# A change to a kernel

A Trainium2 kernel in raw Bass. Each change is traced through the code before it is run; then its result is given, and at the end why.

## The inputs

The reference program's inputs, by name, type and shape:

~~~text
x: float32 [1354, 256]
adj: float32 [1354, 1354]
L0_gnn_W_sa: float32 [256, 256]
L0_gnn_a_sa: float32 [1, 512]
L0_gnn_W_gcnb: float32 [256, 256]
L0_gnn_b_gcnb: float32 [256]
L0_gnn_Wa: float32 [1, 512]
L0_gnn_ba: float32 [1]
L0_gnn_Wb: float32 [1, 512]
L0_gnn_bb: float32 [1]
L0_ffn_gate_w: float32 [256, 16]
L0_ffn_routing_bias: float32 [16]
L0_ffn_w1: float32 [16, 256, 1365]
L0_ffn_w2: float32 [16, 256, 1365]
L0_ffn_w3: float32 [16, 1365, 256]
L0_ffn_sw1: float32 [256, 1365]
L0_ffn_sw2: float32 [256, 1365]
L0_ffn_sw3: float32 [1365, 256]
~~~

## The kernel

This version passes the check below. Parts that the changes do not touch are left out, as marked.

~~~python
from contextlib import ExitStack
import concourse.bass as bass
from concourse import mybir
F32 = mybir.dt.float32
F32R = mybir.dt.float32r
U32 = mybir.dt.uint32
I32 = mybir.dt.int32
ALU = mybir.AluOpType
ACT = mybir.ActivationFunctionType
AX = mybir.AxisListType
P = 128
EPS = 1e-5
# ... lines 13 to 18 left out
def graph_attention_and_routed_experts(nc, x, adjT, w_sa, w_saT, w_gcn, a_cols, attn_cols,
                                       attn_bias, gcn_bias, gate_w, routing_bias, w_ffn, hidden, out):
    NTOK, D = out.shape
    NT = x.shape[0] // P
    NPAD = NT * P
    LAST = NTOK - (NT - 1) * P
    KD = D // P
    NE = gate_w.shape[1]
    NEXP = NE + 1
    CHUNKS = hidden_chunks(hidden)
    NC = len(CHUNKS)
    PIECES = [2 * KD * w + D for w in CHUNKS]
    WCOLS = sum(PIECES)
    AT = [sum(PIECES[:j]) for j in range(NC)]
    LOW_DVE = list(range(0, NC, 4))
    LOW_POOL = [j for j in range(NC) if j % 4]
    EVEN, ODD = (NC + 1) // 2, NC // 2
    WIDE = 3
    SHARED = [WIDE] * (NT // WIDE) + ([NT % WIDE] if NT % WIDE else [])
    NSH = len(SHARED)
    BLOCK = WIDE * P
# ... lines 40 to 44 left out
    XS_TILES = MAX_ROUTED + WIDE
    MAXB = NT
    PW = D + 1 + NE
# ... lines 48 to 56 stand in the diff
    sums = nc.dram_tensor("token_sums", [NPAD + P, D], F32, kind="Internal").ap()
    with ExitStack() as ctx:
        def sem(name):
            return ctx.enter_context(nc.semaphore(name))
        def sb(name, shape, dt=F32):
            return ctx.enter_context(nc.sbuf_tensor(name, shape, dt))
        xres = sb("xres", [P, NT, D])
        xn = sb("xn", [P, NT, PW])
        ident = sb("ident", [P, P])
# ... lines 66 to 68 left out
        gatew = sb("gatew", [P, KD, NE])
# ... lines 70 to 102 left out
        stats = sb("stats", [P, NT, 6])
        mv = sb("mv", [P, NT, 2])
        rstd = sb("rstd", [P, NT])
# ... lines 106 to 112 left out
        node = gsb("node", [P, NT, D + 1])
# ... lines 114 to 116 left out
        xT2 = gsb("xT2", [P, 3, KD, P])
# ... lines 118 to 120 left out
        att = gsb("att", [P, NT, 2])
        rows = ExitStack()
        def rsb(name, shape, dt=F32):
            return rows.enter_context(nc.sbuf_tensor(name, shape, dt))
        xnTh = rsb("xnTh", [P, KD, NPAD], F32R)
        xnTl = rsb("xnTl", [P, KD, NPAD], F32R)
# ... lines 127 to 129 left out
        cv = rsb("cv", [P, KD, 6])
        wsT = rsb("wsT", [P, KD, D])
        ac = rsb("ac", [P, KD, 2])
        srep = rsb("srep", [P, 2, P])
        rows.close()
        e_sb = gsb("e_sb", [P, NT, NPAD])
# ... lines 136 to 143 left out
        xg = esb("xg", [P, WIDE, PW])
        xTf = esb("xTf", [P, KD, BLOCK])
        xTh = esb("xTh", [P, KD, BLOCK], F32R)
        xTl = esb("xTl", [P, KD, BLOCK], F32R)
        hid = esb("hid", [P, 2, BLOCK])
        hh = esb("hh", [P, 2, BLOCK], F32R)
        hl = esb("hl", [P, 2, BLOCK], F32R)
        ysb = esb("ysb", [P, WIDE, D])
        meta = esb("meta", [P, WIDE, PW - D])
        dest = esb("dest", [P, WIDE], U32)
        wcol = esb("wcol", [P, WIDE])
# ... lines 155 to 161 stand in the diff
        xn1_ready, xnT_psum, xnTh_ready, xnT_ready = (
            sem("xn1_ready"), sem("xnT_psum"), sem("xnTh_ready"), sem("xnT_ready"))
        u_psum, u_ready, cwh_ready, cw_ready = sem("u_psum"), sem("u_ready"), sem("cwh_ready"), sem("cw_ready")
        node_psum, node_act, node_dve = sem("node_psum"), sem("node_act"), sem("node_dve")
        srep_ready, srow_psum, srow_ready = sem("srep_ready"), sem("srow_psum"), sem("srow_ready")
        score_v, score_w, score_e, e_ready = sem("score_v"), sem("score_w"), sem("score_e"), sem("e_ready")
        xb_psum, xb_ready = sem("xb_psum"), sem("xb_ready")
        att_sum, att_ready = sem("att_sum"), sem("att_ready")
        xa_psum, z_ready, gn_ready = sem("xa_psum"), sem("z_ready"), sem("gn_ready")
        xn2_ready, xT2_psum, xT2_ready = sem("xn2_ready"), sem("xT2_psum"), sem("xT2_ready")
        gate_psum, gate_read, chosen_ready, pos_psum = (
            sem("gate_psum"), sem("gate_read"), sem("chosen_ready"), sem("pos_psum"))
        counts_ready, slots_ready = sem("counts_ready"), sem("slots_ready")
        gshift, gexp_ready = sem("gshift"), sem("gexp_ready")
        adj_free = sem("adj_free")
        rows_filled = sem("rows_filled")
        stage_in = [sem(f"stage_in{i}") for i in range(STAGE)]
        high_dve, high_act, low_dve, low_pool = sem("high_dve"), sem("high_act"), sem("low_dve"), sem("low_pool")
        x_loaded, xT_psum, xTf_ready, xTh_ready, xT_ready = (
            sem("x_loaded"), sem("xT_psum"), sem("xTf_ready"), sem("xTh_ready"), sem("xT_ready"))
        gate_done, up_done, silu_done, h_done = sem("gate_done"), sem("up_done"), sem("silu_done"), sem("h_done")
        hh_ready, hl_ready, down_done = sem("hh_ready"), sem("hl_ready"), sem("down_done")
        meta_read, meta_ready, pos_read = sem("meta_read"), sem("meta_ready"), sem("pos_read")
        y_taken, y_stored, out_stored = sem("y_taken"), sem("y_stored"), sem("out_stored")
# ... lines 186 to 191 stand in the diff
        def low_wait_before(eng, e, j):
            done, mine = (low_pool, LOW_POOL) if j % 4 else (low_dve, LOW_DVE)
            eng.wait_ge(done, (e - 1) * len(mine) + (mine.index(j) + 1))
# ... lines 195 to 199 left out
        def stage_wait(eng, e, j):
            uses = len(range(j % STAGE, NC, STAGE))
            eng.wait_ge(stage_in[j % STAGE], e * (16 * uses) + 16 * (j // STAGE + 1))
        def piece(buf, j):
            return buf[:, AT[j]:AT[j] + PIECES[j]]
        def raw(j):
# ... lines 206 to 211 stand in the diff
        def load_words(eng, name):
            word = [eng.alloc_register(f"{name}_word{i}") for i in range(WORDS)]
            for i, w in enumerate(word):
                eng.reg_load(w, words_i[0:1, i:i + 1])
            regs = (word, *(eng.alloc_register(f"{name}_{what}") for what in ("odd", "more", "more_now")))
            take_digit(eng, regs)
            return regs
        def take_digit(eng, regs):
# ... lines 220 to 224 left out
            for i, w in enumerate(word):
# ... lines 226 to 229 left out
        def go_on(eng, regs):
            _, _, more_next, more_now = regs
# ... lines 232 to 234 left out
            return eng.snap(regs[1], min_val=0, max_val=1) > 0
        def blocks_more(eng, regs):
            return eng.snap(regs[3], min_val=0, max_val=MAXB // 2)
# ... lines 238 to 244 stand in the diff
            sp.dma_start(ac[:, :, :], a_cols.rearrange("(k p) n -> p k n", p=P)).then_inc(par_in, 16)
            sp.dma_start(cv[:, :, 0:4], attn_cols.rearrange("(k p) n -> p k n", p=P)).then_inc(par_in, 16)
            sp.dma_start(gatew[:, :, :], gate_w.rearrange("(k p) n -> p k n", p=P)).then_inc(par_in, 16)
            sp.dma_start(adj_sb[:, :, :], adjT.rearrange("(n p) i -> p n i", p=P)).then_inc(adj_in, 16)
            sp.dma_start(gbias[:, :], gcn_bias.partition_broadcast(P)).then_inc(late_in, 16)
            sp.dma_start(abias[:, :], attn_bias.partition_broadcast(P)).then_inc(late_in, 16)
            sp.dma_start(rbias[:, :], routing_bias.partition_broadcast(P)).then_inc(late_in, 16)
            sp.wait_ge(numbers, 9 + PER_WORD)
            for r, n in FILLS:
                sp.dma_start(xs[r * P:(r + n) * P, :].rearrange("(q p) d -> p q d", p=P),
                             fill[:, :].unsqueeze(1).to_broadcast([P, n, PW])).then_inc(rows_filled, 16)
            sp.dma_start(sums[NPAD:NPAD + P, :], fill[:, 0:D]).then_inc(y_stored, 16)
            sp.wait_ge(rows_filled, 16 * len(FILLS))
            sp.wait_ge(y_stored, 16)
            sp.wait_ge(adj_free, 1)
            def load_expert(e):
                for j in range(NC):
                    if j >= STAGE:
                        low_wait(sp, e, j - STAGE)
                    elif not (isinstance(e, int) and e == 0):
                        low_wait_before(sp, e, before(j, STAGE))
                    src = w_ffn[e, :, AT[j]:AT[j] + PIECES[j]] if isinstance(e, int) else \
                        w_ffn[bass.ds(e, 1), :, AT[j]:AT[j] + PIECES[j]].rearrange("e p n -> (e p) n")
                    sp.dma_start(raw(j), src).then_inc(stage_in[j % STAGE], 16)
# ... lines 269 to 272 left out
            sp.wait_ge(counts_ready, 1)
# ... lines 274 to 276 left out
            sp.wait_ge(rows_moved, all_added)
# ... lines 278 to 280 left out
            sp.wait_ge(out_stored, 16)
        @block.gpsimd
        def _(pool):
            pool.memset(ident[:, :], 0.0).then_inc(const_set, 1)
# ... lines 285 to 299 left out
            pool.tensor_copy(xn[:, :, D], iota_n[:, :]).then_inc(numbers, 1)
# ... lines 301 to 309 left out
            def split_low(e, p, j):
                high_wait(pool, e, j)
                pool.tensor_tensor(piece(WL[p], j), raw(j), piece(WH[p], j).bitcast(F32),
                                   ALU.subtract).then_inc(low_pool, 1)
# ... lines 314 to 317 left out
            for n in range(NT):
                r = LAST if n == NT - 1 else P
                for k in range(TOPK):
                    pool.indirect_dma_start(
                        out=xs[:, :], out_offset=bass.IndirectOffsetOnAxis(ap=slot_i[0:r, k, n:n + 1], axis=0),
                        in_=xn[0:r, n, :], in_offset=None).then_inc(rows_moved, 16)
# ... lines 324 to 329 left out
            def add_rows(size):
                for t in range(size):
# ... lines 332 to 335 left out
                    pool.indirect_dma_start(
                        out=sums[:, :], out_offset=bass.IndirectOffsetOnAxis(ap=dest[:, t:t + 1], axis=0),
# ... lines 338 to 356 left out
                expert(q * 2 + 1, 0)
                expert(q * 2 + 2, 1)
            expert(NEXP - 2, 0)
# ... lines 360 to 373 stand in the diff
                act.wait_ge(srow_psum, cdiv(c + w, P))
                act.activation(srow[:, c:c + w], ps[b][:, 0:w], ACT.Copy).then_inc(srow_ready, 1)
            for n in range(NT):
                act.wait_ge(node_psum, n + 1)
                act.activation(node[:, n, 0:D], ps[3 + n % 2][:, 0:D], ACT.Copy)
                act.activation(node_adj[:, n, 0:D], ps[3 + n % 2][:, D:2 * D], ACT.Copy).then_inc(node_act, 1)
# ... lines 380 to 382 left out
            act.wait_ge(srow_ready, 3)
            act.wait_ge(node_dve, NT)
            def score(n):
                act.activation(e_sb[:, n, :], srow[:, :], ACT.Identity, bias=scol[:, n, 3:4]).then_inc(score_v, 1)
            score(0)
            for n in range(NT):
# ... lines 389 to 391 left out
                act.activation(e_sb[:, n, :], e_sb[:, n, :], ACT.Exp, scale=-1.0).then_inc(score_e, 1)
                act.wait_ge(xb_psum, n + 1)
                act.activation(xb[:, n, :], ps[3 + n % 2][:, 0:D + 2], ACT.Copy).then_inc(xb_ready, 1)
# ... lines 395 to 415 stand in the diff
                    act.activation(xTf[:, :, 0:2 * P], ps[X_BANK][:, :].rearrange("p (k t) -> p k t", k=KD),
                                   ACT.Copy).then_inc(xTf_ready, 1)
                else:
                    act.activation(xTf[:, :, 2 * P:BLOCK], ps[X_BANK][:, 0:KD * P].rearrange("p (k t) -> p k t", k=KD),
# ... lines 420 to 425 stand in the diff
                act.dma_start(sums[first_row:first_row + size * P, :].rearrange("(q p) d -> p q d", p=P),
                              ysb[:, 0:size, :]).then_inc(y_stored, 16)
            def compute(g, t, size, prep, first=False, rows_next=True, regs=None):
                if rows_next:
# ... lines 430 to 432 left out
                    load_rows(t + size)
                n = size * P
                def high(c):
                    act.wait_ge(h_done, g * NC + (c + 1))
                    if c >= 2:
                        act.wait_ge(down_done, g * NC + (c - 1))
                    elif not first:
                        act.wait_ge(down_done, g * NC)
                    r = CHUNKS[c]
                    act.activation(hh[0:r, c % 2, 0:n], hid[0:r, c % 2, 0:n], ACT.Copy).then_inc(hh_ready, 1)
                for c in range(NC):
                    if c == 2 and isinstance(g, int) and g:
                        store_own(g - 1)
                    act.wait_ge(gate_done, g * NC + (c + 1))
                    if c >= 2:
                        act.wait_ge(hl_ready, g * NC + (c - 1))
                    elif not first:
                        act.wait_ge(hl_ready, g * NC)
                    r = CHUNKS[c]
                    act.activation(hid[0:r, c % 2, 0:n], ps[A_BANK[c % 2]][0:r, 0:n], ACT.Silu).then_inc(silu_done, 1)
# ... lines 453 to 456 left out
                    for j in pieces_at(c, prep):
                        if j % 2:
                            split_high(prep[0], prep[1], j)
                    take_x = TAKE_X_FIRST if first else TAKE_X
                    if first and c == 4:
                        act.wait_ge(gshift, 1)
                        act.activation(top[:, :, 0:TOPK], top[:, :, 0:TOPK], ACT.Exp).then_inc(gexp_ready, 1)
                    if c == take_x[0]:
                        act.wait_ge(xT_ready, g * KD + KD)
                        take_xT(g + 1, 0)
                    if c == take_x[1]:
                        take_xT(g + 1, 1)
                act.wait_ge(up_done, g * NC + NC)
                act.wait_ge(xTf_ready, g * 2 + 4)
                high_xT(0)
# ... lines 472 to 482 stand in the diff
                compute(g, NT - size, size, (1, 1) if g == NSH - 2 else None, first=g == 0,
                        rows_next=g == NSH - 1)
            store_own(NSH - 1)
# ... lines 486 to 513 left out
        def _(dve):
            steps = [0]
            def link(ins):
# ... lines 517 to 545 stand in the diff
                dve.tensor_copy(scol[:, n, :], ps[5 + n % 2][:, 2:6]).then_inc(node_dve, 1)
                dve.wait_ge(node_dve, n + 1)
                if n >= 2:
                    dve.wait_ge(srow_psum, n - 1)
                dve.tensor_copy(srep[:, n % 2, :], scol[:, n, 2:3].to_broadcast([P, P])).then_inc(srep_ready, 1)
            dve.wait_ge(adj_in, 16)
            def mask(n):
                dve.wait_ge(score_e, n + 1)
                dve.scalar_tensor_tensor(out=e_sb[:, n, :], in0=adj_sb[:, n, :], scalar=0.0, in1=e_sb[:, n, :],
                                         op0=ALU.not_equal, op1=ALU.mult).then_inc(e_ready, 1)
            for n in range(NT):
                dve.wait_ge(score_v, n + 1)
                dve.scalar_tensor_tensor(out=e_sb[:, n, :], in0=e_sb[:, n, :], scalar=0.01, in1=e_sb[:, n, :],
                                         op0=ALU.mult, op1=ALU.max).then_inc(score_w, 1)
# ... lines 560 to 564 left out
            dve.wait_ge(late_in, 48)
            link(dve.tensor_tensor(att[:, :, :], xb[:, :, D:D + 2], scol[:, :, 0:2], ALU.add))
            dve.tensor_tensor(att[:, :, :], att[:, :, :], abias[:, :].unsqueeze(1).to_broadcast([P, NT, 2]),
                              ALU.add).then_inc(att_sum, 1)
            link(dve.tensor_tensor(xb[:, :, 0:D], xb[:, :, 0:D], gbias[:, :].unsqueeze(1).to_broadcast([P, NT, D]),
                                   ALU.add))
            dve.wait_ge(att_ready, 1)
            link(dve.tensor_tensor(xb[:, :, 0:D], xb[:, :, 0:D], att[:, :, 1:2].to_broadcast([P, NT, D]), ALU.mult))
            def mix(n):
                pa = ps[n % 3]
                dve.wait_ge(xa_psum, n + 1)
                link(dve.tensor_scalar(small[:, n, 0:1], pa[:, D:D + 1], ATTN_EPS, None, ALU.add))
                link(dve.reciprocal(small[:, n, 1:2], small[:, n, 0:1]))
                link(dve.tensor_tensor(small[:, n, 2:3], small[:, n, 1:2], att[:, n, 0:1], ALU.mult))
                dve.scalar_tensor_tensor(out=z[:, n % 2, :], in0=pa[:, 0:D], scalar=small[:, n, 2:3],
                                         in1=xb[:, n, 0:D], op0=ALU.mult, op1=ALU.add).then_inc(z_ready, 1)
            def add_graph(n):
                dve.wait_ge(gn_ready, n + 1)
                link(dve.tensor_tensor(xres[:, n, :], xres[:, n, :], z[:, n % 2, :], ALU.add))
                link(dve.bn_stats(stats[:, n, :], xres[:, n, :]))
                link(dve.bn_aggr(mv[:, n, :], stats[:, n, :]))
                last = dve.tensor_scalar(rstd[:, n:n + 1], mv[:, n, 1:2], EPS, None, ALU.add)
                if n in GROUP_ENDS:
                    last.then_inc(var_ready, 1)
            def norm(n):
                firsts = [a for a, _ in GROUPS]
                if n in firsts:
                    q = firsts.index(n)
                    dve.wait_ge(std_ready, 2 + q)
                    part = slice(*GROUPS[q])
                    link(dve.reciprocal(rstd[:, part], rstd[:, part]))
# ... lines 596 to 620 stand in the diff
                    dve.tensor_copy(piece(WH[p], j), raw(j)).then_inc(high_dve, 1)
                if j % 4 == 0:
# ... lines 623 to 632 stand in the diff
                for t in ROUTE.get(i - 1, ()):
# ... lines 634 to 645 stand in the diff
                for n in LATE:
                    route(n)
                dve.wait_ge(numbers, 9 + PER_WORD)
                dve.wait_ge(masks, 3)
                link(dve.tensor_copy(top_f[:, :, :], top_i[:, :, 0:TOPK]))
                for k in range(TOPK):
                    last = dve.tensor_tensor(onehot[:, k, :, :], number_e[:, :].unsqueeze(1).to_broadcast([P, NT, NE]),
                                             top_f[:, :, k:k + 1].to_broadcast([P, NT, NE]), ALU.is_equal)
                link(last)
                link(dve.tensor_scalar(onehot[:, :, NT - 1, :], onehot[:, :, NT - 1, :], valid[:, 0:1], None, ALU.mult))
                link(dve.tensor_tensor(pick[:, 0:2, :, :], onehot[:, 0:2, :, :], onehot[:, 2:4, :, :], ALU.add))
                dve.tensor_tensor(chosen[:, :, :], pick[:, 0, :, :], pick[:, 1, :, :], ALU.add).then_inc(chosen_ready, 1)
                dve.tensor_tensor(top_f[:, :, :], top[:, :, 0:TOPK], top[:, :, 0:1].to_broadcast([P, NT, TOPK]),
                                  ALU.subtract).then_inc(gate_read, 1)
                dve.wait_ge(gate_read, NT + 1)
                dve.tensor_copy(top[:, :, 0:TOPK], top_f[:, :, :]).then_inc(gshift, 1)
            def count_tiles():
                dve.wait_ge(pos_psum, 1)
                each = ps[X_BANK][:, NT * NE:2 * NT * NE].rearrange("p (n e) -> p n e", n=NT)
                for n in range(NT):
                    link(dve.tensor_tensor(base[:, n + 1, :], base[:, n, :], each[:, n, :], ALU.add))
                earlier = ps[X_BANK][:, 0:NT * NE].rearrange("p (n e) -> p n e", n=NT)
                dve.tensor_tensor(slot[:, :, :], earlier, base[:, 0:NT, :], ALU.add).then_inc(pos_read, 1)
                dve.wait_ge(pos_read, 1)
            def count_blocks():
# ... lines 671 to 682 left out
                link(dve.scalar_tensor_tensor(out=digits, in0=extra[:, :], scalar=2.0, in1=odd[:, :],
                                              op0=ALU.mult, op1=ALU.add))
                link(dve.tensor_tensor(digit[:, :, :], digit[:, :, :], place[:, :, :], ALU.mult))
# ... lines 686 to 688 left out
            def find_slots():
                link(dve.tensor_tensor(slot0[:, :], tiles_to[:, :], ntile[:, :], ALU.subtract))
                link(dve.tensor_scalar(slot0[:, :], slot0[:, :], float(P), None, ALU.mult))
                link(dve.tensor_tensor(slot[:, :, :], slot[:, :, :], slot0[:, :].unsqueeze(1).to_broadcast([P, NT, NE]),
                                       ALU.add))
                link(dve.tensor_tensor(pick[:, :, :, :], onehot[:, :, :, :],
                                       slot[:, :, :].unsqueeze(1).to_broadcast([P, TOPK, NT, NE]), ALU.mult))
                link(dve.tensor_reduce(slot_k[:, :, :], pick[:, :, :, :], AX.X, ALU.add))
                link(dve.tensor_copy(slot_i[:, :, :], slot_k[:, :, :]))
            def weigh():
                dve.wait_ge(gexp_ready, 1)
                link(dve.tensor_reduce(gsum[:, :], top[:, :, 0:TOPK], AX.X, ALU.add))
                link(dve.reciprocal(gsum[:, :], gsum[:, :]))
                link(dve.tensor_tensor(top_f[:, :, :], top[:, :, 0:TOPK],
                                       gsum[:, :].unsqueeze(2).to_broadcast([P, NT, TOPK]), ALU.mult))
                for k in range(TOPK):
                    last = dve.tensor_tensor(pick[:, k, :, :], onehot[:, k, :, :],
                                             top_f[:, :, k:k + 1].to_broadcast([P, NT, NE]), ALU.mult)
                link(last)
# ... lines 708 to 717 stand in the diff
                    dve.tensor_copy(meta[:, :, :], xg[:, :, D:PW]).then_inc(meta_read, 1)
                def low(c):
                    r = CHUNKS[c]
                    dve.wait_ge(hh_ready, g * NC + (c + 1))
                    dve.tensor_tensor(hl[0:r, c % 2, 0:n], hid[0:r, c % 2, 0:n], hh[0:r, c % 2, 0:n].bitcast(F32),
                                      ALU.subtract).then_inc(hl_ready, 1)
                for c in range(NC):
                    r = CHUNKS[c]
                    dve.wait_ge(up_done, g * NC + (c + 1))
                    dve.wait_ge(silu_done, g * NC + (c + 1))
                    dve.tensor_tensor(hid[0:r, c % 2, 0:n], hid[0:r, c % 2, 0:n], ps[B_BANK[c % 2]][0:r, 0:n], ALU.mult)\
# ... lines 729 to 733 left out
                    for j in pieces_at(c, prep):
                        split(prep[0], prep[1], j)
                    if isinstance(g, int) and g == 0 and c in ROUTING:
                        ROUTING[c]()
                    if e is not None and c == 4:
# ... lines 739 to 741 left out
                        dve.tensor_copy(wcol[:, :], meta[:, :, bass.ds(e, 1)].rearrange("p q a -> p (q a)"))\
                            .then_inc(meta_ready, 1)
                low_xT(g + 1, 0)
                low(NC - 1)
                for k in range(1, KD):
                    low_xT(g + 1, k)
                dve.wait_ge(down_done, g * NC + NC)
                if e is None:
                    dve.wait_ge(y_stored, g * 16 + 16)
                    for q in range(size):
                        dve.tensor_tensor(ysb[:, q, :], ps[Y_BANK[q]][:, 0:D], xres[:, t + q, :], ALU.add)\
                            .then_inc(y_taken, 1)
                else:
                    dve.wait_ge(meta_ready, g + (1 - NSH))
# ... lines 756 to 763 stand in the diff
            dve.reg_mov(block_no, NSH)
            dve.reg_mov(tile_no, NT)
            def routed(size, e, prep, regs=None):
# ... lines 767 to 785 left out
                expert(q * 2 + 2, (q * 2 + 3, 1))
            expert(NEXP - 2, (NEXP - 1, 0))
            expert(NEXP - 1, None)
# ... lines 789 to 806 stand in the diff
                pe.wait_ge(xnT_ready, n + 1)
                if n >= 2:
                    pe.wait_ge(node_act, n - 1)
                    pe.wait_ge(node_dve, n - 1)
                for k in range(KD):
                    for m, (a, w) in enumerate(((xnTh, cwh), (xnTl, cwh), (xnTh, cwl))):
                        pe.matmul(ps[3 + n % 2][:, :], a[:, k, cols], w[:, k, :],
                                  start=(k == 0 and m == 0), stop=(k == KD - 1 and m == 2))
                for k in range(KD):
                    for m, a in enumerate((xnTh, xnTl)):
                        last = pe.matmul(ps[5 + n % 2][:, 0:6], a[:, k, cols].bitcast(F32), cv[:, k, :],
                                         start=(k == 0 and m == 0), stop=(k == KD - 1 and m == 1))
                last.then_inc(node_psum, 1)
            def left_row(n):
                pe.wait_ge(srep_ready, n + 1)
                pe.matmul(ps[n // 4][:, n % 4 * P:(n % 4 + 1) * P], srep[:, n % 2, :], ident[:, :],
# ... lines 823 to 828 stand in the diff
                node_row(n)
                if n:
                    left_row(n - 1)
            left_row(NT - 1)
            pe.wait_ge(adj_in, 16)
            pe.wait_ge(node_act, NT)
            pe.wait_ge(node_dve, NT)
            for i in range(NT):
                if i >= 2:
                    pe.wait_ge(xb_ready, i - 1)
                for n in range(NT):
# ... lines 840 to 874 stand in the diff
                    for k in range(KD):
                        o = (k * len(tiles) + q % 2) * P if half == 0 else k * P
                        last = pe.transpose(ps[X_BANK][:, o:o + P], rows(q)[:, k * P:(k + 1) * P], ident[:, :])
                last.then_inc(xT_psum, 1)
            def own_rows(g):
                first = sum(SHARED[:g])
                return lambda q: xn[:, min(first + q, NT - 1), :]
            def scattered_rows(q):
                return xg[:, q, :]
            def up(p, g, c, n):
                r, at = CHUNKS[c], AT[c]
                for m, (bank, done) in enumerate(((A_BANK, gate_done), (B_BANK, up_done))):
                    terms = [(w, x, k) for w, x in ((WH, xTh), (WL, xTh), (WH, xTl)) for k in range(KD)]
                    for s, (w, x, k) in enumerate(terms):
                        if c == 0 and m == 0 and s == 2 * KD:
                            pe.wait_ge(xT_ready, g * KD + KD)
                        o = at + (m * KD + k) * r
                        last = pe.matmul(ps[bank[c % 2]][0:r, 0:n], w[p][:, o:o + r], x[:, k, 0:n],
                                         start=(s == 0), stop=(s == len(terms) - 1))
                    last.then_inc(done, 1)
            def down(p, g, c, size):
                r, o = CHUNKS[c], AT[c] + 2 * KD * CHUNKS[c]
                pe.wait_ge(hh_ready, g * NC + (c + 1))
                for q in range(size):
                    for s, w in enumerate((WL, WH)):
                        pe.matmul(ps[Y_BANK[q]][:, 0:D], hh[0:r, c % 2, q * P:(q + 1) * P], w[p][0:r, o:o + D],
                                  start=(c == 0 and s == 0), stop=False)
                pe.wait_ge(hl_ready, g * NC + (c + 1))
                for q in range(size):
# ... lines 904 to 925 stand in the diff
                pe.wait_ge(gate_read, NT)
                picked = chosen[:, :, :].rearrange("p n e -> p (n e)")
# ... lines 928 to 934 stand in the diff
                pe.wait_ge(xTh_ready, g * KD + KD)
                for c in range(NC + LAG):
# ... lines 937 to 942 stand in the diff
                    if first and c in ROUTING:
                        ROUTING[c]()
                    if c == 3 and regs is not None:
                        go_on(pe, regs)
                    if c == LAG and first:
                        pe.wait_ge(gate_read, LATE[0])
# ... lines 949 to 952 left out
                    if c == take_x[0]:
                        if loaded:
                            pe.wait_ge(x_loaded, g * 16 + 16 * (2 - NSH))
                        elif g == 0:
                            pe.wait_ge(pos_read, 1)
                        transpose_x(0, next_rows)
                    if c == take_x[1]:
# ... lines 960 to 965 stand in the diff
            for g, size in enumerate(SHARED):
                last_own = g == NSH - 1
# ... lines 968 to 995 left out
def _layout(inputs):
# ... lines 997 to 1008 left out
    ne, _, h = w1.shape
# ... lines 1010 to 1049 left out
~~~

## The check

Each version is built for the chip and then run in the instruction-level simulator with its race detector on. The run must end, and the outputs must be finite and agree with the reference within bounds. A version can fail by a data race, a semaphore race, a deadlock, NaN or inf, wrong values, a read of memory that it has not written, or a refusal by the build. The simulator fills memory that was never written with NaN and refuses most reads of bytes that still belong to an earlier tile.

## Change 1, to the kernel above

~~~diff
--- before.py
+++ after.py
@@ -48,9 +48,8 @@
     STAGE = 4
     GROUPS = [(0, 6), (6, 9), (9, NT)]
     GROUP_ENDS = [b - 1 for _, b in GROUPS]
-    ROUTE = {7: (0, 1), 8: (2, 3), 9: (4, 5), 10: (6, 7, 8)}
-    STEPS = max(ROUTE) + 3
-    LATE = tuple(range(*GROUPS[-1]))
+    ROUTE = {7: (0, 1), 8: (2, 3), 9: (4, 5)}
+    MID, LATE = (tuple(range(*g)) for g in GROUPS[1:])
     def before(j, ring):
         return max(c for c in range(NC) if c % ring == j % ring)
     xs = nc.dram_tensor("expert_inputs", [XS_TILES * P, PW], F32, kind="Internal").ap()
@@ -155,7 +154,8 @@
         experts.close()
         ps = [ctx.enter_context(nc.psum_tensor(f"bank{i}", [P, 512], F32)) for i in range(8)]
         A_BANK, B_BANK, Y_BANK, X_BANK = (0, 2), (1, 3), (4, 5, 6), 7
-        x_in, par_in, adj_in, late_in = sem("x_in"), sem("par_in"), sem("adj_in"), sem("late_in")
+        x_in = [sem(f"x_in{i}") for i in range(2)]
+        par_in, adj_in, late_in = sem("par_in"), sem("adj_in"), sem("late_in")
         const_set, masks, numbers = sem("const_set"), sem("masks"), sem("numbers")
         dve_step = sem("dve_step")
         var_ready, std_ready = sem("var_ready"), sem("std_ready")
@@ -186,6 +186,19 @@
         rows_moved = sem("rows_moved")
         SCATTERS = NT * TOPK
         FILLS = [(r, min(4, XS_TILES - r)) for r in range(0, XS_TILES, 4)]
+        def norm_bank(t):
+            if t in LATE:
+                return X_BANK, (t - LATE[0]) * KD * P, NT
+            if t in MID:
+                q = t - MID[0] + 1
+                return 3 + q // 2, q % 2 * KD * P, LATE[0]
+            return 3 + t % 2, 0, t + 1
+        def gate_bank(t):
+            if t in LATE:
+                return X_BANK, (t - LATE[0]) * NE, NT
+            if t in MID:
+                return 5, (t - MID[0]) * NE, LATE[0]
+            return 5 + t % 2, 0, t + 1
         def low_wait(eng, e, j):
             done, mine = (low_pool, LOW_POOL) if j % 4 else (low_dve, LOW_DVE)
             eng.wait_ge(done, e * len(mine) + (mine.index(j) + 1))
@@ -206,6 +219,7 @@
             return stage[j % STAGE][:, 0:PIECES[j]]
         SPLIT_AT = {0: (0, 1), **{c: (c + 1,) for c in range(1, NC - 4)}, NC - 4: (NC - 3, NC - 2), NC - 3: (NC - 1,)}
         TAKE_X = (5, 7)
+        X_PARTS = [(0, NT // 2), (NT // 2, NT)]
         TAKE_X_FIRST = (7, 9)
         def pieces_at(c, prep):
             return () if prep is None else SPLIT_AT.get(c, ())
@@ -238,7 +252,8 @@
         block = ctx.enter_context(nc.Block())
         @block.sync
         def _(sp):
-            sp.dma_start(xres[:, :, :], x.rearrange("(n p) d -> p n d", p=P)).then_inc(x_in, 16)
+            for i, (a, b) in enumerate(X_PARTS):
+                sp.dma_start(xres[:, a:b, :], x[a * P:b * P, :].rearrange("(n p) d -> p n d", p=P)).then_inc(x_in[i], 16)
             sp.dma_start(cw[:, :, 0:D], w_sa.rearrange("(k p) n -> p k n", p=P)).then_inc(par_in, 16)
             sp.dma_start(cw[:, :, D:2 * D], w_gcn.rearrange("(k p) n -> p k n", p=P)).then_inc(par_in, 16)
             sp.dma_start(wsT[:, :, :], w_saT.rearrange("(k p) n -> p k n", p=P)).then_inc(par_in, 16)
@@ -360,14 +375,14 @@
             expert(NEXP - 1, None)
         @block.scalar
         def _(act):
+            act.wait_ge(var_ready, 1)
+            act.activation(rstd[:, :], rstd[:, :], ACT.Sqrt).then_inc(std_ready, 1)
             act.wait_ge(par_in, 16 * 6)
             act.activation(cwh[:, :, :], cw[:, :, :], ACT.Copy).then_inc(cwh_ready, 1)
-            act.wait_ge(var_ready, 1)
-            act.activation(rstd[:, :], rstd[:, :], ACT.Sqrt).then_inc(std_ready, 1)
             for n in range(NT):
                 act.wait_ge(xnT_psum, n + 1)
                 act.activation(xnTh[:, :, n * P:(n + 1) * P],
-                               ps[n % 2][:, 0:KD * P].rearrange("p (k t) -> p k t", k=KD),
+                               ps[n % 4][:, 0:KD * P].rearrange("p (k t) -> p k t", k=KD),
                                ACT.Copy).then_inc(xnTh_ready, 1)
             def take_srow(b):
                 c, w = b * 512, min(512, NPAD - b * 512)
@@ -395,21 +410,6 @@
             def split_high(e, p, j):
                 stage_wait(act, e, j)
                 act.activation(piece(WH[p], j), raw(j), ACT.Copy).then_inc(high_act, 1)
-            act.wait_ge(att_sum, 1)
-            act.activation(att[:, :, :], att[:, :, :], ACT.Sigmoid).then_inc(att_ready, 1)
-            for n in range(NT):
-                act.wait_ge(z_ready, n + 1)
-                act.activation(z[:, n % 2, :], z[:, n % 2, :], ACT.Sigmoid).then_inc(gn_ready, 1)
-                if n % 2:
-                    split_high(0, 0, n)
-                if n in GROUP_ENDS:
-                    q = GROUP_ENDS.index(n)
-                    part = slice(*GROUPS[q])
-                    act.wait_ge(var_ready, 2 + q)
-                    act.activation(rstd[:, part], rstd[:, part], ACT.Sqrt).then_inc(std_ready, 1)
-            def load_rows(t):
-                act.dma_start(xg[:, :, :], xs[bass.ds((t - NT) * P, BLOCK), :].rearrange("(q p) d -> p q d", p=P))\
-                    .then_inc(x_loaded, 16)
             def take_xT(g, half):
                 act.wait_ge(xT_psum, g * 2 + (half + 1))
                 if half == 0:
@@ -420,6 +420,27 @@
                                    ACT.Copy).then_inc(xTf_ready, 1)
             def high_xT(k):
                 act.activation(xTh[:, k, :], xTf[:, k, :], ACT.Copy).then_inc(xTh_ready, 1)
+            act.wait_ge(att_sum, 1)
+            act.activation(att[:, :, :], att[:, :, :], ACT.Sigmoid).then_inc(att_ready, 1)
+            for n in range(NT):
+                act.wait_ge(z_ready, n + 1)
+                act.activation(z[:, n % 2, :], z[:, n % 2, :], ACT.Sigmoid).then_inc(gn_ready, 1)
+                if n % 2:
+                    split_high(0, 0, n)
+                if n == NT - 1:
+                    take_xT(0, 0)
+                    take_xT(0, 1)
+                    act.wait_ge(xTf_ready, 2)
+                    for k in range(KD):
+                        high_xT(k)
+                if n in GROUP_ENDS:
+                    q = GROUP_ENDS.index(n)
+                    part = slice(*GROUPS[q])
+                    act.wait_ge(var_ready, 2 + q)
+                    act.activation(rstd[:, part], rstd[:, part], ACT.Sqrt).then_inc(std_ready, 1)
+            def load_rows(t):
+                act.dma_start(xg[:, :, :], xs[bass.ds((t - NT) * P, BLOCK), :].rearrange("(q p) d -> p q d", p=P))\
+                    .then_inc(x_loaded, 16)
             def store_own(g):
                 act.wait_ge(y_taken, sum(SHARED[:g + 1]))
                 first_row, size = sum(SHARED[:g]) * P, SHARED[g]
@@ -472,11 +493,6 @@
                 high(NC - 1)
                 for k in range(1, KD):
                     high_xT(k)
-            take_xT(0, 0)
-            take_xT(0, 1)
-            act.wait_ge(xTf_ready, 2)
-            for k in range(KD):
-                high_xT(k)
             for g, size in enumerate(SHARED):
                 if g == NSH - 1:
                     act.wait_ge(rows_moved, 16 * SCATTERS)
@@ -517,29 +533,30 @@
                 steps[0] += 1
                 ins.then_inc(dve_step, 1)
                 dve.wait_ge(dve_step, steps[0])
-            dve.wait_ge(x_in, 16)
-            for n in range(NT):
-                last = dve.bn_stats(stats[:, n, :], xres[:, n, :])
+            for i, (a, b) in enumerate(X_PARTS):
+                dve.wait_ge(x_in[i], 16)
+                for n in range(a, b):
+                    last = dve.bn_stats(stats[:, n, :], xres[:, n, :])
             link(last)
             for n in range(NT):
                 last = dve.bn_aggr(mv[:, n, :], stats[:, n, :])
             link(last)
             dve.tensor_scalar(rstd[:, :], mv[:, :, 1], EPS, None, ALU.add).then_inc(var_ready, 1)
+            dve.wait_ge(std_ready, 1)
+            link(dve.reciprocal(rstd[:, :], rstd[:, :]))
+            for n in range(NT):
+                dve.tensor_scalar(xn[:, n, 0:D], xres[:, n, :], mv[:, n, 0:1], rstd[:, n:n + 1],
+                                  ALU.subtract, ALU.mult).then_inc(xn1_ready, 1)
             dve.wait_ge(cwh_ready, 1)
             dve.tensor_tensor(cwl[:, :, :], cw[:, :, :], cwh[:, :, :].bitcast(F32), ALU.subtract).then_inc(cw_ready, 1)
-            dve.wait_ge(std_ready, 1)
-            link(dve.reciprocal(rstd[:, :], rstd[:, :]))
-            for n in range(NT):
-                dve.tensor_scalar(xn[:, n, 0:D], xres[:, n, :], mv[:, n, 0:1], rstd[:, n:n + 1],
-                                  ALU.subtract, ALU.mult).then_inc(xn1_ready, 1)
             dve.memset(node[:, :, D:D + 1], 1.0)
-            dve.wait_ge(u_psum, 1)
-            dve.tensor_copy(cv[:, :, 4:6], ps[2][:, 0:2 * KD].rearrange("p (k c) -> p k c", k=KD)).then_inc(u_ready, 1)
             for n in range(NT):
                 dve.wait_ge(xnTh_ready, n + 1)
                 cols = slice(n * P, (n + 1) * P)
-                dve.tensor_tensor(xnTl[:, :, cols], ps[n % 2][:, 0:KD * P].rearrange("p (k t) -> p k t", k=KD),
+                dve.tensor_tensor(xnTl[:, :, cols], ps[n % 4][:, 0:KD * P].rearrange("p (k t) -> p k t", k=KD),
                                   xnTh[:, :, cols].bitcast(F32), ALU.subtract).then_inc(xnT_ready, 1)
+            dve.wait_ge(u_psum, 1)
+            dve.tensor_copy(cv[:, :, 4:6], ps[7][:, 0:2 * KD].rearrange("p (k c) -> p k c", k=KD)).then_inc(u_ready, 1)
             for n in range(NT):
                 dve.wait_ge(node_psum, n + 1)
                 dve.tensor_copy(node_adj[:, n, D:D + 2], ps[5 + n % 2][:, 0:2])
@@ -596,25 +613,21 @@
                 dve.tensor_scalar(xn[:, n, 0:D], xres[:, n, :], mv[:, n, 0:1], rstd[:, n:n + 1],
                                   ALU.subtract, ALU.mult).then_inc(xn2_ready, 1)
             def take_xT2(n):
-                if n in LATE:
-                    bank, o = X_BANK, (n - LATE[0]) * KD * P
-                    dve.wait_ge(xT2_psum, NT)
-                else:
-                    bank, o = 3 + n % 2, 0
-                    dve.wait_ge(xT2_psum, n + 1)
+                bank, o, count = norm_bank(n)
+                dve.wait_ge(xT2_psum, count)
                 dve.tensor_copy(xT2[:, n % 3, :, :], ps[bank][:, o:o + KD * P].rearrange("p (k t) -> p k t", k=KD))\
                     .then_inc(xT2_ready, 1)
             def route(n):
-                if n in LATE:
-                    bank, o = X_BANK, (n - LATE[0]) * NE
-                    dve.wait_ge(gate_psum, NT)
-                else:
-                    bank, o = 5 + n % 2, 0
-                    dve.wait_ge(gate_psum, n + 1)
+                bank, o, count = gate_bank(n)
+                dve.wait_ge(gate_psum, count)
                 dve.tensor_tensor(gates[:, n, :], ps[bank][:, o:o + NE], rbias[:, :], ALU.add).then_inc(gate_read, 1)
                 dve.wait_ge(gate_read, n + 1)
                 link(dve.max(top[:, n, :], gates[:, n, :]))
                 link(dve.max_index(top_i[:, n, :], top[:, n, :], gates[:, n, :]))
+            def low_xT(g, k):
+                dve.wait_ge(xTh_ready, g * KD + (k + 1))
+                dve.tensor_tensor(xTl[:, k, :], xTf[:, k, :], xTh[:, k, :].bitcast(F32), ALU.subtract)\
+                    .then_inc(xT_ready, 1)
             def split(e, p, j):
                 if j % 2 == 0:
                     stage_wait(dve, e, j)
@@ -623,10 +636,9 @@
                     high_wait(dve, e, j)
                     dve.tensor_tensor(piece(WL[p], j), raw(j), piece(WH[p], j).bitcast(F32), ALU.subtract)\
                         .then_inc(low_dve, 1)
-            for i in range(STEPS):
-                if i < NT:
-                    mix(i)
-                if 1 <= i <= NT:
+            for i in range(NT - 1):
+                mix(i)
+                if i:
                     add_graph(i - 1)
                 for t in ROUTE.get(i, ()):
                     norm(t)
@@ -634,12 +646,31 @@
                     take_xT2(t)
                 for t in ROUTE.get(i - 2, ()):
                     route(t)
-                if 2 <= i < 2 + NC:
-                    split(0, 0, i - 2)
+                if i:
+                    split(0, 0, i - 1)
+            mix(NT - 1)
+            add_graph(NT - 2)
+            for j in range(NT - 2, NC):
+                split(0, 0, j)
+            add_graph(NT - 1)
+            for t in ROUTE[NT - 2]:
+                take_xT2(t)
+            for t in ROUTE[NT - 3]:
+                route(t)
+            for k in range(KD):
+                low_xT(0, k)
+            for t in MID:
+                norm(t)
+            for t in ROUTE[NT - 2]:
+                route(t)
+            for t in MID:
+                take_xT2(t)
             def norm_late():
                 for n in LATE:
                     norm(n)
             def take_late():
+                for n in MID:
+                    route(n)
                 for n in LATE:
                     take_xT2(n)
             def choose():
@@ -708,10 +739,6 @@
                 link(dve.tensor_tensor(pick[:, 0:2, :, :], pick[:, 0:2, :, :], pick[:, 2:4, :, :], ALU.add))
                 dve.tensor_tensor(xn[:, :, D + 1:PW], pick[:, 0, :, :], pick[:, 1, :, :], ALU.add).then_inc(slots_ready, 1)
             ROUTING = {0: norm_late, 1: take_late, 2: choose, 4: count_tiles, 5: count_blocks, 6: find_slots, 7: weigh}
-            def low_xT(g, k):
-                dve.wait_ge(xTh_ready, g * KD + (k + 1))
-                dve.tensor_tensor(xTl[:, k, :], xTf[:, k, :], xTh[:, k, :].bitcast(F32), ALU.subtract)\
-                    .then_inc(xT_ready, 1)
             def compute(g, t, size, e, prep, regs=None):
                 n = size * P
                 if e is not None:
@@ -756,8 +783,6 @@
                     for q in range(size):
                         dve.tensor_scalar(ysb[:, q, :], ps[Y_BANK[q]][:, 0:D], wcol[:, q:q + 1], None, ALU.mult)\
                             .then_inc(y_taken, 1)
-            for k in range(KD):
-                low_xT(0, k)
             for g, size in enumerate(SHARED):
                 compute(g, sum(SHARED[:g]), size, None, (1, 1) if g == NSH - 2 else None)
             block_no, tile_no = dve.alloc_register("dve_block"), dve.alloc_register("dve_tile")
@@ -789,18 +814,19 @@
         @block.tensor
         def _(pe):
             pe.wait_ge(masks, 1)
-            pe.wait_ge(par_in, 16 * 6)
-            for c in range(KD):
-                for k in range(KD):
-                    last = pe.matmul(ps[2][:, 2 * c:2 * c + 2], wsT[:, k, c * P:(c + 1) * P], ac[:, k, :],
-                                     start=(k == 0), stop=(k == KD - 1))
-            last.then_inc(u_psum, 1)
+            def w_columns():
+                pe.wait_ge(par_in, 16 * 6)
+                for c in range(KD):
+                    for k in range(KD):
+                        last = pe.matmul(ps[7][:, 2 * c:2 * c + 2], wsT[:, k, c * P:(c + 1) * P], ac[:, k, :],
+                                         start=(k == 0), stop=(k == KD - 1))
+                last.then_inc(u_psum, 1)
             def transpose_xn(n):
                 pe.wait_ge(xn1_ready, n + 1)
-                if n >= 2:
-                    pe.wait_ge(xnT_ready, n - 1)
+                if n >= 4:
+                    pe.wait_ge(xnT_ready, n - 3)
                 for k in range(KD):
-                    last = pe.transpose(ps[n % 2][:, k * P:(k + 1) * P], xn[:, n, k * P:(k + 1) * P], ident[:, :])
+                    last = pe.transpose(ps[n % 4][:, k * P:(k + 1) * P], xn[:, n, k * P:(k + 1) * P], ident[:, :])
                 last.then_inc(xnT_psum, 1)
             def node_row(n):
                 cols = slice(n * P, (n + 1) * P)
@@ -823,6 +849,8 @@
                           start=True, stop=True).then_inc(srow_psum, 1)
             for n in range(NT):
                 transpose_xn(n)
+                if n == 3:
+                    w_columns()
             pe.wait_ge(u_ready, 1)
             pe.wait_ge(cw_ready, 1)
             for n in range(NT):
@@ -840,35 +868,40 @@
                     last = pe.matmul(ps[3 + i % 2][:, 0:D + 2], adj_sb[:, n, i * P:(i + 1) * P], node_adj[:, n, :],
                                      start=(n == 0), stop=(n == NT - 1))
                 last.then_inc(xb_psum, 1)
-            for i in range(STEPS):
-                if i < NT:
+            def gate(t):
+                pe.wait_ge(xT2_ready, t + 1)
+                if t in ROUTE[NT - 2] or t not in MID + LATE and t >= 2:
+                    pe.wait_ge(gate_read, t - 1)
+                bank, o, _ = gate_bank(t)
+                for k in range(KD):
+                    last = pe.matmul(ps[bank][:, o:o + NE], xT2[:, t % 3, k, :], gatew[:, k, :],
+                                     start=(k == 0), stop=(k == KD - 1))
+                last.then_inc(gate_psum, 1)
+            def transpose_norm(t):
+                pe.wait_ge(xn2_ready, t + 1)
+                if t < MID[0] and t >= 2:
+                    pe.wait_ge(xT2_ready, t - 1)
+                bank, o, _ = norm_bank(t)
+                for k in range(KD):
+                    last = pe.transpose(ps[bank][:, o + k * P:o + (k + 1) * P], xn[:, t, k * P:(k + 1) * P], ident[:, :])
+                last.then_inc(xT2_psum, 1)
+            for i in range(NT):
+                if i == 0:
+                    pe.wait_ge(srow_ready, 3)
+                if i >= 3:
+                    pe.wait_ge(z_ready, i - 2)
+                for n in range(NT):
                     if i == 0:
-                        pe.wait_ge(srow_ready, 3)
-                    if i >= 3:
-                        pe.wait_ge(z_ready, i - 2)
-                    for n in range(NT):
-                        if i == 0:
-                            pe.wait_ge(e_ready, n + 1)
-                        last = pe.matmul(ps[i % 3][:, 0:D + 1], e_sb[:, n, i * P:(i + 1) * P], node[:, n, 0:D + 1],
-                                         start=(n == 0), stop=(n == NT - 1))
-                    last.then_inc(xa_psum, 1)
+                        pe.wait_ge(e_ready, n + 1)
+                    last = pe.matmul(ps[i % 3][:, 0:D + 1], e_sb[:, n, i * P:(i + 1) * P], node[:, n, :],
+                                     start=(n == 0), stop=(n == NT - 1))
+                last.then_inc(xa_psum, 1)
                 for t in ROUTE.get(i - 2, ()):
-                    pe.wait_ge(xT2_ready, t + 1)
-                    if t >= 2:
-                        pe.wait_ge(gate_read, t - 1)
-                    for k in range(KD):
-                        last = pe.matmul(ps[5 + t % 2][:, 0:NE], xT2[:, t % 3, k, :], gatew[:, k, :],
-                                         start=(k == 0), stop=(k == KD - 1))
-                    last.then_inc(gate_psum, 1)
+                    gate(t)
                 for t in ROUTE.get(i - 1, ()):
-                    pe.wait_ge(xn2_ready, t + 1)
-                    if t >= 2:
-                        pe.wait_ge(xT2_ready, t - 1)
                     if t == 0:
                         pe.wait_ge(xb_ready, NT)
-                    for k in range(KD):
-                        last = pe.transpose(ps[3 + t % 2][:, k * P:(k + 1) * P], xn[:, t, k * P:(k + 1) * P], ident[:, :])
-                    last.then_inc(xT2_psum, 1)
+                    transpose_norm(t)
             def transpose_x(half, rows):
                 tiles = (0, 1) if half == 0 else (2,)
                 for q in tiles:
@@ -904,22 +937,21 @@
                     last = pe.matmul(ps[Y_BANK[q]][:, 0:D], hl[0:r, c % 2, q * P:(q + 1) * P], WH[p][0:r, o:o + D],
                                      start=False, stop=(c == NC - 1))
                 last.then_inc(down_done, 1)
-            def transpose_late():
-                pe.wait_ge(xn2_ready, NT)
+            def transpose_mid():
+                pe.wait_ge(xT2_ready, MID[0])
+                for t in MID:
+                    transpose_norm(t)
+            def middle():
+                pe.wait_ge(gate_read, MID[0])
+                for t in MID:
+                    gate(t)
                 pe.wait_ge(xTf_ready, 2)
                 for t in LATE:
-                    for k in range(KD):
-                        o = ((t - LATE[0]) * KD + k) * P
-                        last = pe.transpose(ps[X_BANK][:, o:o + P], xn[:, t, k * P:(k + 1) * P], ident[:, :])
-                    last.then_inc(xT2_psum, 1)
+                    transpose_norm(t)
             def gate_late():
                 pe.wait_ge(xT2_ready, NT)
                 for t in LATE:
-                    o = (t - LATE[0]) * NE
-                    for k in range(KD):
-                        last = pe.matmul(ps[X_BANK][:, o:o + NE], xT2[:, t % 3, k, :], gatew[:, k, :],
-                                         start=(k == 0), stop=(k == KD - 1))
-                    last.then_inc(gate_psum, 1)
+                    gate(t)
             def positions():
                 pe.wait_ge(masks, 3)
                 pe.wait_ge(chosen_ready, 1)
@@ -928,7 +960,7 @@
                 pe.matmul(ps[X_BANK][:, 0:NT * NE], tri[:, :], picked, start=True, stop=True)
                 pe.matmul(ps[X_BANK][:, NT * NE:2 * NT * NE], ones[:, :], picked, start=True, stop=True)\
                     .then_inc(pos_psum, 1)
-            ROUTING = {1: transpose_late, 2: gate_late, 3: positions}
+            ROUTING = {0: transpose_mid, 1: middle, 2: gate_late, 3: positions}
             def compute(g, t, size, p, e, next_rows, loaded, regs=None):
                 first = isinstance(g, int) and g == 0
                 take_x = TAKE_X_FIRST if first else TAKE_X
@@ -937,6 +969,8 @@
                     if c < NC:
                         if e is not None:
                             low_wait(pe, e, c)
+                        if c == 1 and first:
+                            pe.wait_ge(xT2_ready, LATE[0])
                         if c >= 2:
                             pe.wait_ge(h_done, g * NC + (c - 1))
                         up(p, g, c, size * P)
@@ -960,6 +994,8 @@
                         pe.wait_ge(xTf_ready, g * 2 + 3)
                         transpose_x(1, next_rows)
             transpose_x(0, own_rows(0))
+            for t in ROUTE[NT - 2]:
+                gate(t)
             pe.wait_ge(xTf_ready, 1)
             transpose_x(1, own_rows(0))
             pe.wait_ge(z_ready, NT)
~~~

### Trace

1. Hunks in order.
 - ROUTE loses key 10, and MID and LATE come from GROUPS.
 - x_in becomes two semaphores.
 - norm_bank and gate_bank choose banks 3 to 7.
 - X_PARTS splits the x load into two DMAs on xres.
 - ACT: Sqrt moves before the cwh copy, xnTh reads ps[n % 4], and take_xT(0, ·) and high_xT move into the z loop at n == NT-1.
 - DVE: bn_stats in two parts, cwl after xn, the u copy from ps[7] after xnTl, take/route through the helpers, a new tail after mix.
 - PE: w_columns on ps[7] after tile 3, four transpose banks, gate, transpose_norm, transpose_mid, middle, and a wait on xT2_ready before up at c == 1.

2. Sizes. `matmul(ps[3 + n % 2][:, :]` with 2·D columns gives D = 256 and KD = 2. STEPS was max(ROUTE)+3 = 13, and two late tiles of 256 columns fill X_BANK, so NT = 11. MID = (6, 7, 8) and LATE = (9, 10). ROUTE[NT-2] = (4, 5) and ROUTE[NT-3] = (2, 3) both exist. SHARED = [3, 3, 3, 2].

3. Load of x. Parts (0,5) and (5,11) each have their own semaphore, and DVE waits 16 on each before the matching bn_stats. Each of the two counts can be met by one DMA only. Every later xres reader shown runs after both.

4. Start on ACT. var_ready 1, Sqrt, std_ready 1, then par_in 96. The par_in DMAs are cw twice, wsT, ac, cv and gatew, which is six. DVE waits std_ready, writes xn, then waits cwh_ready. ACT needs nothing from DVE between those two, so there is no cycle.

5. Four banks for xn. Tile 4 reuses bank 0 after xnT_ready 1, and tile 10 reuses bank 2 after xnT_ready 7, which is tile 6. Each count follows DVE's read, and DVE itself waited for ACT's xnTh_ready. In this phase bank 7 is written only by w_columns. Does PE reach it? It waits only for par_in, after tile 3, and DVE copies it after all eleven xnTl.

6. Can node_row(0) overwrite bank 3 while tile 7 is still being read? node_row waits only for xnT_ready n+1, but `pe.wait_ge(u_ready, 1)` stands before the loop. The u copy follows every xnTl on DVE's strict FIFO queue, so u_ready implies that all eleven tiles were read by ACT and DVE. left_row into banks 0 to 2 is covered by the same wait. cv[:, :, 4:6] is also written by then.

7. Main loop, PE against DVE. PE i=8: transposes 0, 1. i=9: gates 0, 1, transposes 2, 3. i=10: xa(10), gates 2, 3, transposes 4, 5. DVE i=7: norm 0, 1. i=8: norm 2, 3, take 0, 1. i=9: norm 4, 5, take 2, 3, route 0, 1. gate(2) needs xT2_ready 3 and gate_read 1, both from DVE i=9. DVE i=9 needs xT2_psum 4 and gate_psum 2, both from PE i=9. mix(10) needs xa_psum 11, issued before gate(2). The chain moves forward.

8. Group roots. ACT at n=5 waits var_ready 2 from add_graph(5), reached at DVE i=6, which needs gn_ready 6, given before that wait. At n=8, var_ready 3 comes from add_graph(8) at i=9. Both are reachable.

9. Weight splits. DVE now splits j at i=j+1, then j=9 to NC-1. The old bounds (2 + NC within 13 steps) allow NC up to 11, and ACT gives odd j up to 9. Piece 10 needs piece 6 lowered by Pool, whose high part DVE made at i=7. Piece 9 needs piece 5, high at ACT n=5. split(10) stands before add_graph(10) and needs nothing from it.

10. DVE tail: add_graph(10), take 4, 5, route 2, 3, low_xT, norm 6 to 8, route 4, 5, take 6 to 8. ACT at n=10 gives gn_ready 11, then waits xT_psum 1, given by PE's transpose_x(0) after xa(10). PE then does gate(4), needing xT2_ready 5 and gate_read 3, and gate(5), needing 6 and 4. DVE gives both before low_xT. Then transpose_x(1) gives xT_psum 2, ACT makes xTh, and low_xT proceeds. Only after that does ACT wait for var_ready 4, already given by add_graph(10). No cycle.

11. xT2 slots (t % 3). take(5) writes slot 2, last read by gate(2), while DVE has not yet routed 2. It waited for xT2_psum 6, and PE issued transpose 5 after gate(2); the Trainium skill, on TensorE, says MATMULs complete in program order. take(6), (7), (8) follow route 3, 4, 5. take(9), (10) follow route(6) and (7), each waiting gate_psum 9.

12. MID banks. t=6: bank 3 at 256. t=7: bank 4 at 0. t=8: bank 4 at 256. transpose_mid waits xT2_ready 6, so the tiles 4, 5 in banks 4 and 3 have been read. DVE's takes wait the count 9, so DVE does not read bank 3 or 4 while PE writes them. up at c=1 writes bank 3 and waits xT2_ready 9 first. up at c=0 uses banks 0 and 1, free after z_ready 11.

13. MID gates lie in bank 5 at 0, NE, 2·NE. middle waits gate_read 6, so gate(4) and gate(5) have been read. Each group starts and stops before the next, and a start clears bits, not data, as the Trainium skill's PSUM page states. down into banks 4 to 6 waits gate_read 9 at c == LAG, which follows both the takes and the routes of MID.

14. LATE. middle waits xTf_ready 2 before touching X_BANK, then xn2_ready 10 and 11. DVE's norm_late at c=0 needs std_ready 4, given by ACT before its compute. DVE c=1 needs up_done 2, which PE issues before middle; its routes then wait gate_psum 9 from middle, and its takes xT2_psum 11. gate_late waits xT2_ready 11, and the choose routes wait gate_psum 11. positions waits gate_read 11. Does transpose_mid at c=0 need DVE beyond compute? It needs xn2_ready 9, given in the tail. It closes.

15. Earlier ACT writes of xTf and xTh. These are esb buffers that may share addresses with graph buffers. node and e_sb: PE's last reads precede xT_psum 1 in order. xb, att, small: z_ready 11 follows mix(10). z itself is still read by add_graph(9) and (10) when ACT may write xTf; formerly var_ready 4 came first. The allocation lines of z and of the experts stack are left out, so the overlap cannot be shown. xT2 lives beside xTf during compute, so the overlay does not reach it; z may be equally clear.

16. Own rows. transpose_x(0) reads xn tiles 0 and 1, and half 1 reads tile 2. PE has passed xn2_ready 6. The names take_xT, high_xT and low_xT are defined before their new calls. No new operand breaks an engine rule.

17. Weighing. No printed line gives a race, a cycle or a stale read. The riskiest new printed access is the MID transposes into bank 3, closed by `pe.wait_ge(xT2_ready, LATE[0])`. The residual risk is z against xTf in unseen allocation, which would be a data race. The forecast is a pass.

Verdict before the run: it passes the check (chance of passing: 80 in 100).

### Result

The version passed the check.

## Why change 1 passed

A near version failed with a semaphore race:

~~~text
SemaphoreRace: DVE (I-3572) waits for semaphore $100 x_in >= 16, which can be met by SP (I-52) (incremented it to 16) and also by SP (I-53) (incremented it to 32): on hardware the wait may pass after either.
~~~

From that version to this one:

~~~diff
--- before.py
+++ after.py
@@ -155,5 +155,6 @@
         ps = [ctx.enter_context(nc.psum_tensor(f"bank{i}", [P, 512], F32)) for i in range(8)]
         A_BANK, B_BANK, Y_BANK, X_BANK = (0, 2), (1, 3), (4, 5, 6), 7
-        x_in, par_in, adj_in, late_in = sem("x_in"), sem("par_in"), sem("adj_in"), sem("late_in")
+        x_in = [sem(f"x_in{i}") for i in range(2)]
+        par_in, adj_in, late_in = sem("par_in"), sem("adj_in"), sem("late_in")
         const_set, masks, numbers = sem("const_set"), sem("masks"), sem("numbers")
         dve_step = sem("dve_step")
@@ -252,6 +253,6 @@
         @block.sync
         def _(sp):
-            for a, b in X_PARTS:
-                sp.dma_start(xres[:, a:b, :], x[a * P:b * P, :].rearrange("(n p) d -> p n d", p=P)).then_inc(x_in, 16)
+            for i, (a, b) in enumerate(X_PARTS):
+                sp.dma_start(xres[:, a:b, :], x[a * P:b * P, :].rearrange("(n p) d -> p n d", p=P)).then_inc(x_in[i], 16)
             sp.dma_start(cw[:, :, 0:D], w_sa.rearrange("(k p) n -> p k n", p=P)).then_inc(par_in, 16)
             sp.dma_start(cw[:, :, D:2 * D], w_gcn.rearrange("(k p) n -> p k n", p=P)).then_inc(par_in, 16)
@@ -534,5 +535,5 @@
                 dve.wait_ge(dve_step, steps[0])
             for i, (a, b) in enumerate(X_PARTS):
-                dve.wait_ge(x_in, 16 * (i + 1))
+                dve.wait_ge(x_in[i], 16)
                 for n in range(a, b):
                     last = dve.bn_stats(stats[:, n, :], xres[:, n, :])
~~~

The easiest place to break is the split load of `xres`. Two DMAs from one queue are in flight together, and `bn_stats` on the first tiles starts while the second may still be landing. `x_in = [sem(f"x_in{i}") for i in range(2)]`, with `.then_inc(x_in[i], 16)` and `dve.wait_ge(x_in[i], 16)`, keeps it right: only one DMA can raise each count.

The near version used one `x_in` and `dve.wait_ge(x_in, 16 * (i + 1))`. The message names a DVE wait for `x_in >= 16` that SP (I-52) or SP (I-53) can meet. In that version only the two `xres` loads raise `x_in`, and only the wait before tiles 0 to 4 asks for 16. Reaching 16 did not prove that `xres[:, 0:5, :]` had landed.

The deciding rule is in the message, and the Trainium skill's DMA page agrees: a DMA's engines finish independently, so with two DMAs in flight on one semaphore a later one's increments can fill an earlier one's count. Issue order on SP is no completion order.

The shared `par_in` stays safe in the printed waits because they ask for the full `16 * 6` of six DMAs. The reordered PSUM use also holds, for example through `pe.wait_ge(xT2_ready, LATE[0])` before `up` writes bank 3. The chip itself is not run.

The trace in hindsight. The forecast was right. Step 3 closed the place where the near version failed: a semaphore per part, each count met by one DMA only. Step 17 nevertheless ranked the MID transposes as the riskiest access.

Step 12 is false in "tiles 4, 5 in banks 4 and 3": `return 3 + t % 2, 0, t + 1` puts tile 4 in bank 3 and tile 5 in bank 4. Its wait `xT2_ready` 6 covers both, so its conclusion stands.

Step 15 rested on left-out allocation lines for `z` beside `xTf`. The pass shows no race reported there in the simulator; it does not reveal the layout.

To carry over. When one load is split into several DMAs so that work can start on the first part, check that each partial wait uses a semaphore only that part's DMA raises, or that each increment the wait does not count is ordered after the wait or after the increments it counts; a wait for the full total leaves none of the load's increments uncounted.
